# A change to a kernel

A Trainium2 kernel in raw Bass. Each change is traced through the code before it is run; then its result is given, and at the end why.

## The inputs

From the reference program:

~~~python
kernel_name = 'mk_conv_seq_d4_conv_nchw256_r4_36d872'
~~~

The reference program's inputs, by name, type and shape:

~~~text
x: float32 [4, 64, 16, 16]
L0_conv_Wq: float32 [32, 64]
L0_conv_bq: float32 [32]
L0_conv_Wk: float32 [32, 64]
L0_conv_bk: float32 [32]
L0_conv_Wv: float32 [64, 64]
L0_conv_bv: float32 [64]
L1_conv_Wf: float32 [8, 64]
L1_conv_bf: float32 [8]
L1_conv_Wg: float32 [8, 64]
L1_conv_bg: float32 [8]
L1_conv_Wh: float32 [64, 64]
L1_conv_bh: float32 [64]
L1_conv_gamma: float32 [1]
L2_conv_Wq: float32 [64, 64]
L2_conv_Wk: float32 [64, 64]
L2_conv_Wv: float32 [64, 64]
L2_conv_gamma: float32 [1]
L3_conv_gn_w: float32 [64]
L3_conv_gn_b: float32 [64]
L3_conv_qkv_w: float32 [192, 64]
L3_conv_qkv_b: float32 [192]
L3_conv_proj_w: float32 [64, 64]
L3_conv_proj_b: float32 [64]
L3_conv_gproj_w: float32 [64, 64]
L3_conv_gproj_b: float32 [64]
~~~

## The kernel

This version passes the check below.

~~~python
from contextlib import ExitStack
import numpy as np
import concourse.bass as bass
from concourse import mybir
B, C, N = 4, 64, 256
PAIRS = 2
P = 128
HALF = N // 2
HID0 = 32
HID1 = 8
HEADS, HD = 8, 8
GROUP = 2
KINDS1 = 4
KINDS3 = 3
Q_LOW = (2, 3)
K_LOW = (1, 3)
QUAD = 32
MAXROW = KINDS3 * HD
HPG = P // QUAD
EPS = 1e-5
GROUPS = [
    [("wq0", P), ("wk0", P), ("wv0", P), ("vb0", P), ("cols", 16)],
    [("ident", P), ("w1", P), ("wv1", P), ("vb1", P)],
    [("wq2", P), ("wk2", P), ("wv2", P), ("fold", C), ("gavg", P)],
    [("wq3", P), ("wk3", P), ("wv3", P), ("vb3", P), ("wg3", P), ("wp3", P)],
]
COLS = ["bq0", "bk0", "b1", "low1", "gamma1", "gamma2", "bq3", "bk3", "ones_rows", "keep_rows",
        "gn_w", "gn_b", "proj_b", "gproj_b"]
def places():
    at, where, spans = 0, {}, []
    for group in GROUPS:
        first = at
        for name, width in group:
            where[name] = (at, width)
            at += width
        spans.append((first, at))
    return where, spans, at
def l3_bank_a_items():
    order = [("proj", 0)]
    for s in range(4):
        order += [("score", s, j) for j in range(HPG)]
        if s < 3:
            order.append(("proj", s + 1))
        order.append(("aug", s))
        if s == 2:
            order.append(("turn", 0))
    order += [("turn", 1), ("back",), ("out",)]
    return order
def conv_attention_chain(nc: bass.Bass, x: bass.AP, pack: bass.AP, out: bass.AP):
    f32, f32r = mybir.dt.float32, mybir.dt.float32r
    ALU, ACT, AX = mybir.AluOpType, mybir.ActivationFunctionType, mybir.AxisListType
    where, spans, width = places()
    x_pairs = x.rearrange("(p b) c h w -> p (b c) (h w)", p=PAIRS)
    out_pairs = out.rearrange("(p b) c h w -> p (b c) (h w)", p=PAIRS)
    A_ORDER = l3_bank_a_items()
    A_ITEM = {item: n for n, item in enumerate(A_ORDER)}
    R = range(PAIRS)
    with ExitStack() as ctx:
        def sb(name, shape, dt=f32):
            return ctx.enter_context(nc.sbuf_tensor(name, shape, dt))
        def pair_sb(name, shape, dt=f32):
            return [sb(f"{name}{p}", shape, dt) for p in R]
        def pair_sem(name):
            return [ctx.enter_context(nc.semaphore(f"{name}{p}")) for p in R]
        W = sb("W", [P, width])
        def w(name):
            a, n = where[name]
            return W[:, a:a + n]
        def col(name):
            a = where["cols"][0] + COLS.index(name)
            return W[:, a:a + 1]
        ident = w("ident")
        ident_r = sb("ident_r", [P, P], f32r)
        low_bias1 = sb("low_bias1", [P, 1])
        X = pair_sb("X", [P, N])
        Qs = pair_sb("Q", [P, N])
        Ks = pair_sb("K", [P, N])
        V = pair_sb("V", [P, 2, P])
        VS = pair_sb("VS", [P, 2, P])
        M1 = pair_sb("M1", [P, N], f32r)
        F1 = pair_sb("F1", [C, N], f32r)
        G1 = pair_sb("G1", [C, N], f32r)
        NM = [[sb(f"NM{p}{b}", [P, 2]) for b in range(2)] for p in R]
        SUM = [[sb(f"SUM{p}{b}", [P, 2]) for b in range(2)] for p in R]
        RS = [[sb(f"RS{p}{b}", [P, 2]) for b in range(2)] for p in R]
        E = [[sb(f"E{p}{b}", [P, 2, N]) for b in range(2)] for p in R]
        ET = [[sb(f"ET{p}{b}", [P, 2, N]) for b in range(2)] for p in R]
        ST6 = pair_sb("ST6", [P, 6])
        MV = pair_sb("MV", [P, 2])
        GM = pair_sb("GM", [P, 8])
        half_pow = sb("half_pow", [P, 1])
        XN = pair_sb("XN", [P, N])
        QH, QL = pair_sb("QH", [P, N], f32r), pair_sb("QL", [P, N], f32r)
        KH, KL = pair_sb("KH", [P, N], f32r), pair_sb("KL", [P, N], f32r)
        sel = {k: sb(f"sel_{k}", [P, HEADS, QUAD], f32r) for k in ("qh", "ql", "kh", "kl")}
        QKS = [[sb(f"QKS{p}{i}", [P, 2, N], f32r) for i in range(2)] for p in R]
        QSA = pair_sb("QSA", [P, N], f32r)
        NM3 = pair_sb("NM3", [P, 2, HPG])
        AUGW = pair_sb("AUGW", [P, 2, P], f32r)
        E3 = [[[sb(f"E3{p}{i}{t}", [P, 2, 2, N]) for t in range(2)] for i in range(2)] for p in R]
        VA = [[sb(f"VA{p}{b}", [P, 2, HEADS, QUAD]) for b in range(2)] for p in R]
        OS = pair_sb("OS", [P, 2, N])
        R3 = pair_sb("R3", [P, 4, HPG])
        ON = pair_sb("ON", [P, 2, 2, C])
        OT = pair_sb("OT", [P, N])
        Y = pair_sb("Y", [P, N])
        PS = [ctx.enter_context(nc.psum_tensor(f"PS{p}", [P, 2048], f32)) for p in R]
        bank_a = [PS[p][:, 0:512] for p in R]
        bank_b = [PS[p][:, 512:1024] for p in R]
        bank_c = [PS[p][:, 1024:1536] for p in R]
        bank_d = [PS[p][:, 1536:2048] for p in R]
        bank_bc = [PS[p][:, 512:1536] for p in R]
        x_loaded = pair_sem("x_loaded")
        w_loaded = [ctx.enter_context(nc.semaphore(f"w_loaded{g}")) for g in range(len(GROUPS))]
        prep_vector = ctx.enter_context(nc.semaphore("prep_vector"))
        prep_pool = ctx.enter_context(nc.semaphore("prep_pool"))
        q_made, k_made, v_made = pair_sem("q_made"), pair_sem("k_made"), pair_sem("v_made")
        q_out, k_out, v_out = pair_sem("q_out"), pair_sem("k_out"), pair_sem("v_out")
        high_out = pair_sem("high_out")
        scores = pair_sem("scores")
        maxima = pair_sem("maxima")
        exps = pair_sem("exps")
        recips = pair_sem("recips")
        divided = pair_sem("divided")
        turned = pair_sem("turned")
        turned_out = pair_sem("turned_out")
        turned_out1 = pair_sem("turned_out1")
        mixed = pair_sem("mixed")
        x_new = pair_sem("x_new")
        stat = pair_sem("stat")
        group_mean, rstd, xn_out, gfeat_made = (pair_sem(n) for n in
                                                ("group_mean", "rstd", "xn_out", "gfeat_made"))
        q_high, q_low, k_high, k_low = (pair_sem(n) for n in ("q_high", "q_low", "k_high", "k_low"))
        a_full = pair_sem("a_full")
        maxima3, max_high = pair_sem("maxima3"), pair_sem("max_high")
        max_parts, aug_out = pair_sem("max_parts"), pair_sem("aug_out")
        stack_out = pair_sem("stack_out")
        scores3, exps3, mixed3 = pair_sem("scores3"), pair_sem("exps3"), pair_sem("mixed3")
        o_out, recips3, on_out, ot_out = (pair_sem(n) for n in ("o_out", "recips3", "on_out", "ot_out"))
        y_out, stored = pair_sem("y_out"), pair_sem("stored")
        block = ctx.enter_context(nc.Block())
        @block.sync
        def _(sp):
            sp.dma_start(X[0][:, :], x_pairs[0]).then_inc(x_loaded[0], 16)
            for g, (a, z) in enumerate(spans):
                sp.dma_start(W[:, a:z], pack[:, a:z]).then_inc(w_loaded[g], 16)
                if g == 0:
                    sp.dma_start(X[1][:, :], x_pairs[1]).then_inc(x_loaded[1], 16)
            for p in R:
                sp.wait_ge(y_out[p], 1)
                sp.dma_start(out_pairs[p], Y[p][:, :]).then_inc(stored[p], 16)
            for p in R:
                sp.wait_ge(stored[p], 16)
        @block.gpsimd
        def _(pool):
            for p in R:
                pool.memset(AUGW[p][:, :, :].bitcast(f32), 0.0).then_inc(prep_pool, 1)
                for b in range(2):
                    pool.memset(VA[p][b][:, :, :, :], 0.0).then_inc(prep_pool, 1)
            for k in sel:
                pool.memset(sel[k][:, :, :].bitcast(f32), 0.0).then_inc(prep_pool, 1)
            pool.memset(half_pow[:, :], -0.5).then_inc(prep_pool, 1)
            zeroed = 3 * PAIRS + len(sel) + 1
            pool.wait_ge(prep_pool, zeroed)
            for p in R:
                for b in range(2):
                    pool.memset(VA[p][b][:, :, :, HD:HD + 1], 1.0).then_inc(prep_pool, 1)
            pool.wait_ge(w_loaded[1], 16)
            pool.wait_ge(w_loaded[2], 16)
            pool.tensor_copy(ident_r[:, :], ident).then_inc(prep_pool, 1)
            fold = w("fold").rearrange("p (h d) -> p h d", d=HD)
            for side, low in (("q", Q_LOW), ("k", K_LOW)):
                for kind in range(KINDS3):
                    part = side + ("l" if kind in low else "h")
                    pool.tensor_copy(sel[part][:, :, kind * HD:(kind + 1) * HD], fold)\
                        .then_inc(prep_pool, 1)
            for p in R:
                pool.wait_ge(stat[p], 5)
                pool.tensor_tensor(GM[p][:, 3:4], GM[p][:, 2:3], half_pow[:, :], ALU.pow)\
                    .then_inc(rstd[p], 1)
        PREPARED = 3 * PAIRS + 4 + 1 + 2 * PAIRS + 1 + 2 * KINDS3
        @block.tensor
        def _(pe):
            def halves(t, rows, half):
                return t[rows, half * HALF:(half + 1) * HALF]
            def values(p, lhs, weights):
                for half in range(2):
                    mm = pe.matmul(bank_c[p][:, half * P:(half + 1) * P],
                                   lhs[:, half * HALF:(half + 1) * HALF], weights,
                                   start=True, stop=True)
                mm.then_inc(v_made[p], 1)
            def project(layer, p):
                if layer == 0:
                    pe.wait_ge(x_loaded[p], 16)
                    if p == 0:
                        pe.wait_ge(w_loaded[0], 16)
                else:
                    if p == 0:
                        pe.wait_ge(w_loaded[layer], 16)
                    pe.wait_ge(x_new[p], layer)
                if layer == 1:
                    pe.matmul(bank_a[p][:, 0:N], w("w1"), X[p][:, :], start=True, stop=True)\
                        .then_inc(q_made[p], 1)
                    values(p, X[p], w("wv1"))
                    return
                pe.matmul(bank_a[p][:, 0:N], w(f"wq{layer}"), X[p][:, :], start=True, stop=True)\
                    .then_inc(q_made[p], 1)
                pe.matmul(bank_b[p][:, 0:N], w(f"wk{layer}"), X[p][:, :], start=True, stop=True)\
                    .then_inc(k_made[p], 1)
                values(p, X[p], w(f"wv{layer}"))
            def score(layer, p):
                pe.wait_ge(q_out[p], layer + 1)
                pe.wait_ge(k_out[p], layer + 1)
                lhs, rhs = (F1[p], G1[p]) if layer == 1 else (Qs[p], Ks[p])
                k = QUAD if layer == 1 else C
                for b, bank in enumerate((bank_a[p], bank_b[p])):
                    rows = slice(b * k, b * k + k)
                    for half in range(2):
                        mm = pe.matmul(bank[:, half * N:(half + 1) * N], halves(lhs, rows, half),
                                       rhs[rows, :], start=True, stop=True)
                    mm.then_inc(scores[p], 1)
            def turn(layer, p):
                for b, bank in enumerate((bank_a[p], bank_b[p])):
                    pe.wait_ge(divided[p], 2 * layer + b + 1)
                    if layer == 0 and p == 0 and b == 0:
                        pe.wait_ge(w_loaded[1], 16)
                    for m in range(2):
                        for n in range(2):
                            tp = pe.transpose(bank[:, m * N + n * HALF:m * N + (n + 1) * HALF],
                                              E[p][b][:, n, m * HALF:(m + 1) * HALF], ident)
                    tp.then_inc(turned[p], 1)
            def mix(layer, p):
                pe.wait_ge(v_out[p], layer + 1)
                if layer == 1:
                    pe.wait_ge(divided[p], 4)
                else:
                    pe.wait_ge(turned_out[p], layer // 2 + 1)
                    pe.wait_ge(turned_out1[p], layer // 2 + 1)
                lhs, rhs = (VS[p], E[p]) if layer == 1 else (V[p], ET[p])
                for m in range(2):
                    for b in range(2):
                        mm = pe.matmul(bank_c[p][b * C:(b + 1) * C, 0:N],
                                       lhs[:, m, b * C:(b + 1) * C], rhs[b][:, m, :],
                                       start=(m == 0), stop=(m == 1))
                mm.then_inc(mixed[p], 1)
            for layer in range(3):
                project(layer, 0)
                if layer > 0:
                    mix(layer - 1, 1)
                score(layer, 0)
                project(layer, 1)
                if layer != 1:
                    turn(layer, 0)
                score(layer, 1)
                mix(layer, 0)
                if layer != 1:
                    turn(layer, 1)
            def group_means(p):
                pe.wait_ge(stat[p], 2)
                pe.matmul(bank_d[p][:, 0:2], w("gavg"), MV[p][:, :], start=True, stop=True)\
                    .then_inc(group_mean[p], 1)
            def project3(p):
                if p == 0:
                    pe.wait_ge(w_loaded[3], 16)
                pe.wait_ge(xn_out[p], 1)
                pe.matmul(bank_d[p][:, 0:1], w("wg3"), GM[p][:, 6:7], start=True, stop=True)\
                    .then_inc(gfeat_made[p], 1)
                pe.matmul(bank_a[p][:, 0:N], w("wq3"), XN[p][:, :], start=True, stop=True)\
                    .then_inc(q_made[p], 1)
                pe.matmul(bank_b[p][:, 0:N], w("wk3"), XN[p][:, :], start=True, stop=True)\
                    .then_inc(k_made[p], 1)
                values(p, XN[p], w("wv3"))
            def a_turn(p, item):
                if A_ITEM[item] > 0:
                    name, *at = A_ORDER[A_ITEM[item] - 1]
                    if name == "proj":
                        pe.wait_ge(stack_out[p], at[0] + 1)
                    elif name == "score":
                        pe.wait_ge(maxima3[p], 4 * at[0] + at[1] + 1)
                    elif name == "aug":
                        pe.wait_ge(aug_out[p], at[0] + 1)
                    elif name == "turn":
                        pe.wait_ge(on_out[p], at[0] + 1)
                    else:
                        pe.wait_ge(ot_out[p], 1)
            def stacks(s, p):
                b, g = divmod(s, 2)
                rows = slice(b * C, (b + 1) * C)
                a_turn(p, ("proj", s))
                if s == 0:
                    pe.wait_ge(prep_pool, PREPARED)
                    pe.wait_ge(q_low[p], 1)
                    pe.wait_ge(q_high[p], 1)
                    pe.wait_ge(k_high[p], 1)
                    pe.wait_ge(k_low[p], 1)
                for i, (side, hi, lo) in enumerate((("q", QH, QL), ("k", KH, KL))):
                    for part, t in (("h", hi), ("l", lo)):
                        lhs = sel[side + part][rows, g * HPG:(g + 1) * HPG, :]
                        mm = pe.matmul(bank_a[p][:, i * N:(i + 1) * N],
                                       lhs.rearrange("c h r -> c (h r)"), t[p][rows, :],
                                       start=(part == "h"), stop=(part == "l"))
                mm.then_inc(a_full[p], 1)
            def score3(s, j, p):
                a_turn(p, ("score", s, j))
                pe.wait_ge(stack_out[p], s + 1)
                t = QKS[p][s % 2]
                rows = slice(j * QUAD, j * QUAD + MAXROW)
                for half in range(2):
                    mm = pe.matmul(bank_a[p][:, half * N:(half + 1) * N],
                                   t[rows, 0, half * HALF:(half + 1) * HALF], t[rows, 1, :],
                                   start=True, stop=True)
                mm.then_inc(a_full[p], 1)
            def max_rows(s, p):
                a_turn(p, ("aug", s))
                pe.wait_ge(max_parts[p], s + 1)
                for half in range(2):
                    mm = pe.matmul(bank_a[p][:, half * HALF:(half + 1) * HALF],
                                   AUGW[p][:, half, :], ident_r[:, :], start=True, stop=True)
                mm.then_inc(a_full[p], 1)
            def score_t(s, two, p):
                i = 2 * s + two
                if i == 0:
                    pe.wait_ge(v_out[p], 4)
                else:
                    pe.wait_ge(exps3[p], i)
                if two == 0:
                    pe.wait_ge(aug_out[p], s + 1)
                for m in range(2):
                    for i in range(2):
                        j = 2 * two + i
                        rows = slice(j * QUAD, (j + 1) * QUAD)
                        to = (2 * i + m) * N
                        mm = pe.matmul(bank_bc[p][:, to:to + N],
                                       QKS[p][s % 2][rows, 1, m * HALF:(m + 1) * HALF],
                                       QSA[p][rows, :], start=True, stop=True)
                mm.then_inc(scores3[p], 1)
            def mix3(s, p):
                b, g = divmod(s, 2)
                pe.wait_ge(exps3[p], 2 * s + 2)
                if s == 2:
                    pe.wait_ge(o_out[p], 1)
                for m in range(2):
                    for j in range(HPG):
                        e = E3[p][s % 2][j // 2][:, j % 2, m, :]
                        mm = pe.matmul(bank_d[p][j * QUAD:(j + 1) * QUAD, g * N:(g + 1) * N],
                                       VA[p][b][:, m, g * HPG + j, :], e,
                                       start=(m == 0), stop=(m == 1))
                mm.then_inc(mixed3[p], 1)
            def turn3(b, p):
                a_turn(p, ("turn", b))
                pe.wait_ge(o_out[p], b + 1)
                for half in range(2):
                    for g in range(2):
                        i = 2 * half + g
                        tp = pe.transpose(bank_a[p][:, i * P:(i + 1) * P],
                                          OS[p][:, g, half * HALF:(half + 1) * HALF], ident)
                tp.then_inc(a_full[p], 1)
            def back3(p):
                a_turn(p, ("back",))
                pe.wait_ge(on_out[p], 2)
                for half in range(2):
                    tp = pe.transpose(bank_a[p][:, half * HALF:(half + 1) * HALF],
                                      ON[p][:, half, :, :].rearrange("q b c -> q (b c)"), ident)
                tp.then_inc(a_full[p], 1)
            def out3(p):
                a_turn(p, ("out",))
                pe.wait_ge(ot_out[p], 1)
                pe.matmul(bank_a[p][:, 0:N], w("wp3"), OT[p][:, :], start=True, stop=True)\
                    .then_inc(a_full[p], 1)
            group_means(0)
            mix(2, 1)
            project3(0)
            group_means(1)
            stacks(0, 0)
            project3(1)
            stacks(0, 1)
            for s in range(5):
                now, before = s < 4, s > 0
                for p in R:
                    if now:
                        score3(s, 0, p)
                    if before:
                        score_t(s - 1, 0, p)
                for p in R:
                    if now:
                        score3(s, 1, p)
                    if before:
                        score_t(s - 1, 1, p)
                for j in (2, 3):
                    for p in R:
                        if now:
                            score3(s, j, p)
                        if before and j == 3:
                            mix3(s - 1, p)
                for p in R:
                    if s < 3:
                        stacks(s + 1, p)
                    if now:
                        max_rows(s, p)
                if s == 2:
                    for p in R:
                        turn3(0, p)
            for step in (lambda p: turn3(1, p), back3, out3):
                for p in R:
                    step(p)
        @block.scalar
        def _(act):
            def queries(layer, p):
                if layer == 0 and p == 0:
                    act.wait_ge(prep_vector, 1)
                act.wait_ge(q_made[p], layer + 1)
                if layer == 0:
                    act.activation(Qs[p][:, :], bank_a[p][:, 0:N], ACT.Identity, bias=col("bq0"))\
                        .then_inc(q_out[p], 1)
                elif layer == 1:
                    act.activation(M1[p][:, :], bank_a[p][:, 0:N], ACT.Identity,
                                   bias=low_bias1[:, :], scale=col("low1")).then_inc(high_out[p], 1)
                else:
                    act.activation(Qs[p][:, :], bank_a[p][:, 0:N], ACT.Copy).then_inc(q_out[p], 1)
                    act.wait_ge(v_made[p], 3)
                    act.activation(V[p][:, :, :].rearrange("t h c -> t (h c)"), bank_c[p][:, 0:N],
                                   ACT.Copy).then_inc(v_out[p], 1)
            def exponents(layer, p):
                for b, bank in enumerate((bank_a[p], bank_b[p])):
                    act.wait_ge(maxima[p], 2 * layer + b + 1)
                    for half in range(2):
                        e = act.activation(E[p][b][:, half, :], bank[:, half * N:(half + 1) * N],
                                           ACT.Exp, bias=NM[p][b][:, half:half + 1],
                                           accum_out=SUM[p][b][:, half:half + 1])
                    e.then_inc(exps[p], 1)
            def turned_copy(layer, p):
                act.wait_ge(turned[p], 2 * (layer // 2) + 1)
                act.activation(ET[p][0][:, :, :].rearrange("m h n -> m (h n)"), bank_a[p][:, :],
                               ACT.Copy).then_inc(turned_out[p], 1)
            for layer in range(3):
                queries(layer, 0)
                exponents(layer, 0)
                queries(layer, 1)
                if layer != 1:
                    turned_copy(layer, 0)
                exponents(layer, 1)
                if layer != 1:
                    turned_copy(layer, 1)
            def high_parts(p):
                act.wait_ge(q_made[p], 4)
                act.activation(QH[p][:, :], bank_a[p][:, 0:N], ACT.Identity, bias=col("bq3"))\
                    .then_inc(q_high[p], 1)
                act.wait_ge(k_made[p], 3)
                act.wait_ge(stat[p], 11)
                act.activation(KH[p][:, :], bank_b[p][:, 0:N], ACT.Identity, bias=GM[p][:, 2:3])\
                    .then_inc(k_high[p], 1)
            def stack_copy(s, p):
                act.wait_ge(a_full[p], A_ITEM[("proj", s)] + 1)
                if s >= 2:
                    act.wait_ge(scores3[p], 2 * (s - 2) + 2)
                act.activation(QKS[p][s % 2][:, :, :].rearrange("r i n -> r (i n)"), bank_a[p][:, :],
                               ACT.Identity, bias=col("ones_rows"))\
                    .then_inc(stack_out[p], 1)
            def exps_t(s, two, p):
                act.wait_ge(scores3[p], 2 * s + two + 1)
                if s >= 2:
                    act.wait_ge(mixed3[p], s - 1)
                act.activation(E3[p][s % 2][two][:, :, :, :].rearrange("k j m q -> k (j m q)"),
                               bank_bc[p][:, :], ACT.Exp, scale=float(HD) ** -0.5)\
                    .then_inc(exps3[p], 1)
            def o_copy(b, p):
                act.wait_ge(mixed3[p], 2 * (b + 1))
                act.activation(OS[p][:, :, :].rearrange("r g n -> r (g n)"), bank_d[p][:, :],
                               ACT.Copy).then_inc(o_out[p], 1)
            for p in R:
                high_parts(p)
                stack_copy(0, p)
            for s in range(5):
                if s > 0:
                    for two in range(2):
                        for p in R:
                            exps_t(s - 1, two, p)
                if s in (2, 4):
                    for p in R:
                        o_copy(s // 2 - 1, p)
                if s < 3:
                    for p in R:
                        stack_copy(s + 1, p)
            for p in R:
                act.wait_ge(a_full[p], A_ITEM[("back",)] + 1)
                act.activation(OT[p][:, :], bank_a[p][:, 0:N], ACT.Copy).then_inc(ot_out[p], 1)
        @block.vector
        def _(dve):
            dve.wait_ge(w_loaded[0], 16)
            dve.tensor_tensor(low_bias1[:, :], col("b1"), col("low1"), ALU.mult)\
                .then_inc(prep_vector, 1)
            def keys_and_values(layer, p):
                if layer == 1:
                    dve.wait_ge(high_out[p], 1)
                    for dst, rows, done in ((F1, slice(0, C), q_out), (G1, slice(C, P), k_out)):
                        dve.scalar_tensor_tensor(dst[p][:, :], bank_a[p][rows, 0:N],
                                                 col("b1")[rows, :], M1[p][rows, :].bitcast(f32),
                                                 ALU.add, ALU.subtract).then_inc(done[p], 1)
                else:
                    dve.wait_ge(k_made[p], layer // 2 + 1)
                    if layer == 0:
                        dve.tensor_scalar(Ks[p][:, :], bank_b[p][:, 0:N], col("bk0"), None, ALU.add)\
                            .then_inc(k_out[p], 1)
                    else:
                        dve.tensor_copy(Ks[p][:, :], bank_b[p][:, 0:N]).then_inc(k_out[p], 1)
                if layer < 2:
                    dve.wait_ge(v_made[p], layer + 1)
                    bias = w(f"vb{layer}").unsqueeze(1).broadcast_to([P, 2, P])
                    dve.tensor_tensor(V[p][:, :, :], bank_c[p][:, 0:N].rearrange(
                        "t (h c) -> t h c", h=2), bias, ALU.add).then_inc(v_out[p], 1)
            def row_maxima(layer, p):
                for b, bank in enumerate((bank_a[p], bank_b[p])):
                    i = 2 * layer + b
                    dve.wait_ge(scores[p], i + 1)
                    dve.tensor_reduce(NM[p][b][:, :], bank.rearrange("r (h c) -> r h c", h=2), AX.X,
                                      ALU.max, negate=True).then_inc(maxima[p], 1)
            def divide(layer, p):
                for b in range(2):
                    i = 2 * layer + b
                    dve.wait_ge(exps[p], i + 1)
                    dve.reciprocal(RS[p][b][:, :], SUM[p][b][:, :]).then_inc(recips[p], 1)
                    dve.wait_ge(recips[p], i + 1)
                    if layer == 1:
                        cols = slice(b * C, (b + 1) * C)
                        dve.wait_ge(v_out[p], 2)
                        dve.tensor_tensor(VS[p][:, :, cols], V[p][:, :, cols],
                                          RS[p][b][:, :].unsqueeze(2).broadcast_to([P, 2, C]),
                                          ALU.mult).then_inc(divided[p], 1)
                    else:
                        for half in range(2):
                            d = dve.tensor_scalar(E[p][b][:, half, :], E[p][b][:, half, :],
                                                  RS[p][b][:, half:half + 1], None, ALU.mult)
                        d.then_inc(divided[p], 1)
            def turned_copy(layer, p):
                dve.wait_ge(turned[p], 2 * (layer // 2) + 2)
                dve.tensor_copy(ET[p][1][:, :, :].rearrange("m h n -> m (h n)"), bank_b[p][:, :])\
                    .then_inc(turned_out1[p], 1)
            def residual(layer, p):
                dve.wait_ge(mixed[p], layer + 1)
                if layer == 0:
                    dve.tensor_tensor(X[p][:, :], bank_c[p][:, 0:N], X[p][:, :], ALU.add)\
                        .then_inc(x_new[p], 1)
                else:
                    dve.scalar_tensor_tensor(X[p][:, :], bank_c[p][:, 0:N], col(f"gamma{layer}"),
                                             X[p][:, :], ALU.mult, ALU.add).then_inc(x_new[p], 1)
            for layer in range(3):
                keys_and_values(layer, 0)
                if layer > 0:
                    residual(layer - 1, 1)
                row_maxima(layer, 0)
                divide(layer, 0)
                keys_and_values(layer, 1)
                row_maxima(layer, 1)
                if layer != 1:
                    turned_copy(layer, 0)
                residual(layer, 0)
                divide(layer, 1)
                if layer != 1:
                    turned_copy(layer, 1)
            def small(p, n, ins):
                ins.then_inc(stat[p], 1)
                dve.wait_ge(stat[p], n)
            def statistics(p):
                dve.wait_ge(x_new[p], 3)
                small(p, 1, dve.bn_stats(ST6[p][:, :], X[p][:, :]))
                small(p, 2, dve.bn_aggr(MV[p][:, :], ST6[p][:, :]))
            def normalise(p):
                m = GM[p]
                dve.wait_ge(group_mean[p], 1)
                small(p, 3, dve.tensor_tensor(m[:, 0:1], bank_d[p][:, 0:1], MV[p][:, 0:1],
                                              ALU.subtract))
                small(p, 4, dve.tensor_tensor(m[:, 1:2], m[:, 0:1], m[:, 0:1], ALU.mult))
                small(p, 5, dve.scalar_tensor_tensor(m[:, 2:3], bank_d[p][:, 1:2], EPS, m[:, 1:2],
                                                     ALU.add, ALU.add))
                dve.wait_ge(rstd[p], 1)
                small(p, 6, dve.tensor_tensor(m[:, 4:5], m[:, 3:4], col("gn_w"), ALU.mult))
                small(p, 7, dve.tensor_tensor(m[:, 7:8], bank_d[p][:, 0:1], m[:, 4:5], ALU.mult))
                small(p, 8, dve.tensor_tensor(m[:, 5:6], col("gn_b"), m[:, 7:8], ALU.subtract))
                small(p, 9, dve.scalar_tensor_tensor(m[:, 6:7], MV[p][:, 0:1], m[:, 4:5],
                                                     m[:, 5:6], ALU.mult, ALU.add))
                dve.tensor_scalar(XN[p][:, :], X[p][:, :], m[:, 4:5], m[:, 5:6], ALU.mult, ALU.add)\
                    .then_inc(xn_out[p], 1)
            def global_feature(p):
                m = GM[p]
                dve.wait_ge(gfeat_made[p], 1)
                small(p, 10, dve.tensor_scalar(m[:, 0:1], bank_d[p][:, 0:1], col("gproj_b"), 0.1,
                                               ALU.add, ALU.mult))
                small(p, 11, dve.tensor_tensor(m[:, 2:3], m[:, 0:1], col("bk3"), ALU.add))
                small(p, 12, dve.tensor_tensor(m[:, 1:2], m[:, 0:1], col("proj_b"), ALU.add))
            def low_parts(p):
                dve.wait_ge(q_high[p], 1)
                dve.scalar_tensor_tensor(QL[p][:, :], bank_a[p][:, 0:N], col("bq3"),
                                         QH[p][:, :].bitcast(f32), ALU.add, ALU.subtract)\
                    .then_inc(q_low[p], 1)
                dve.wait_ge(k_high[p], 1)
                dve.scalar_tensor_tensor(KL[p][:, :], bank_b[p][:, 0:N], GM[p][:, 2:3],
                                         KH[p][:, :].bitcast(f32), ALU.add, ALU.subtract)\
                    .then_inc(k_low[p], 1)
            def values3(p):
                dve.wait_ge(v_made[p], 4)
                if p == 0:
                    dve.wait_ge(prep_pool, PREPARED)
                for b in range(2):
                    src = bank_c[p][:, 0:N].rearrange("t (h b e d) -> t h b e d", h=2, b=2, d=HD)
                    bias = w("vb3")[:, 0:C].rearrange("t (e d) -> t e d", d=HD)
                    v = dve.tensor_tensor(VA[p][b][:, :, :, 0:HD], src[:, :, b],
                                          bias.unsqueeze(1).broadcast_to([P, 2, HEADS, HD]), ALU.add)
                v.then_inc(v_out[p], 1)
            def maxima_of(s, j, p):
                dve.wait_ge(a_full[p], A_ITEM[("score", s, j)] + 1)
                dve.tensor_reduce(NM3[p][:, :, j], bank_a[p].rearrange("q (h k) -> q h k", h=2),
                                  AX.X, ALU.max, negate=True).then_inc(maxima3[p], 1)
            def parts_of_maxima(s, p):
                dve.wait_ge(maxima3[p], 4 * s + 4)
                to = AUGW[p][:, :, :].rearrange("q h (j r) -> q h j r", r=QUAD)
                dve.tensor_copy(to[:, :, :, MAXROW], NM3[p][:, :, :]).then_inc(max_high[p], 1)
                dve.wait_ge(max_high[p], s + 1)
                dve.tensor_tensor(to[:, :, :, MAXROW + 1], NM3[p][:, :, :],
                                  to[:, :, :, MAXROW].bitcast(f32), ALU.subtract)\
                    .then_inc(max_parts[p], 1)
            def add_max_rows(s, p):
                dve.wait_ge(a_full[p], A_ITEM[("aug", s)] + 1)
                if s > 0:
                    dve.wait_ge(scores3[p], 2 * s)
                dve.scalar_tensor_tensor(QSA[p][:, :], QKS[p][s % 2][:, 0, :].bitcast(f32),
                                         col("keep_rows"), bank_a[p][:, 0:N], ALU.mult, ALU.add)\
                    .then_inc(aug_out[p], 1)
            def divide3(b, p):
                item = A_ITEM[("turn", b)]
                dve.wait_ge(a_full[p], item + 1)
                src = bank_a[p].rearrange("q (i j r) -> q i j r", i=4, r=QUAD)
                dve.reciprocal(R3[p][:, :, :], src[:, :, :, HD]).then_inc(recips3[p], 1)
                dve.wait_ge(recips3[p], b + 1)
                for half in range(2):
                    d = dve.tensor_tensor(
                        ON[p][:, half, b, :].rearrange("q (i j d) -> q i j d", i=2, d=HD),
                        src[:, 2 * half:2 * half + 2, :, 0:HD],
                        R3[p][:, 2 * half:2 * half + 2, :].unsqueeze(3).broadcast_to([P, 2, HPG, HD]),
                        ALU.mult)
                d.then_inc(on_out[p], 1)
            statistics(0)
            residual(2, 1)
            normalise(0)
            statistics(1)
            global_feature(0)
            low_parts(0)
            values3(0)
            normalise(1)
            global_feature(1)
            low_parts(1)
            values3(1)
            for s in range(4):
                for j in range(HPG):
                    for p in R:
                        maxima_of(s, j, p)
                for p in R:
                    parts_of_maxima(s, p)
                for p in R:
                    add_max_rows(s, p)
                if s == 2:
                    for p in R:
                        divide3(0, p)
            for p in R:
                divide3(1, p)
            for p in R:
                dve.wait_ge(a_full[p], A_ITEM[("out",)] + 1)
                dve.scalar_tensor_tensor(Y[p][:, :], bank_a[p][:, 0:N], GM[p][:, 1:2], X[p][:, :],
                                         ALU.add, ALU.add).then_inc(y_out[p], 1)
def packed(i):
    where, _, width = places()
    pack = np.zeros((P, width), np.float32)
    def put(name, t):
        a, n = where[name]
        pack[:t.shape[0], a:a + t.shape[1]] = t
    def both(name, wt):
        a, _ = where[name]
        for b in range(2):
            pack[b * C:(b + 1) * C, a + b * C:a + b * C + wt.shape[1]] = wt
    def column(name, v):
        pack[:, where["cols"][0] + COLS.index(name)] = v
    both("wq0", i["L0_conv_Wq"].T)
    both("wk0", i["L0_conv_Wk"].T)
    both("wv0", i["L0_conv_Wv"].T)
    both("wv1", i["L1_conv_Wh"].T)
    both("wq2", i["L2_conv_Wq"].T)
    both("wk2", i["L2_conv_Wk"].T)
    both("wv2", i["L2_conv_Wv"].T)
    qkv, qkv_b = i["L3_conv_qkv_w"], i["L3_conv_qkv_b"]
    both("wq3", qkv[0:C].T)
    both("wk3", qkv[C:2 * C].T)
    both("wv3", qkv[2 * C:3 * C].T)
    both("wg3", i["L3_conv_gproj_w"].T)
    both("wp3", i["L3_conv_proj_w"].T)
    a, _ = where["w1"]
    for side, name in enumerate(("L1_conv_Wf", "L1_conv_Wg")):
        for b in range(2):
            at = a + side * C + b * KINDS1 * HID1
            pack[b * C:(b + 1) * C, at:at + KINDS1 * HID1] = np.tile(i[name].T, (1, KINDS1))
    for name, v in (("vb0", i["L0_conv_bv"]), ("vb1", i["L1_conv_bh"]), ("vb3", qkv_b[2 * C:])):
        put(name, np.tile(v, (P, 2)))
    pad = np.zeros(C - HID0, np.float32)
    column("bq0", np.tile(np.concatenate([i["L0_conv_bq"], pad]), 2))
    column("bk0", np.tile(np.concatenate([i["L0_conv_bk"], pad]), 2))
    column("b1", np.concatenate([np.tile(i["L1_conv_bf"], 2 * KINDS1),
                                 np.tile(i["L1_conv_bg"], 2 * KINDS1)]))
    column("gamma1", i["L1_conv_gamma"][0])
    column("gamma2", i["L2_conv_gamma"][0])
    column("bq3", np.tile(qkv_b[0:C], 2))
    column("bk3", np.tile(qkv_b[C:2 * C], 2))
    for name, v in (("gn_w", i["L3_conv_gn_w"]), ("gn_b", i["L3_conv_gn_b"]),
                    ("proj_b", i["L3_conv_proj_b"]), ("gproj_b", i["L3_conv_gproj_b"])):
        column(name, np.tile(v, 2))
    rows = np.arange(P)
    column("low1", np.concatenate([np.isin(rows[:C] // HID1 % KINDS1, Q_LOW),
                                   np.isin(rows[:C] // HID1 % KINDS1, K_LOW)]))
    column("ones_rows", (rows % QUAD == MAXROW) | (rows % QUAD == MAXROW + 1))
    column("keep_rows", rows % QUAD < MAXROW)
    put("ident", np.eye(P))
    put("fold", np.eye(C)[rows % C])
    put("gavg", (rows[:, None] // GROUP == rows[None, :] // GROUP) / GROUP)
    return pack
def kernel(**inputs):
    import concourse.bacc as bacc
    from concourse.bass_utils import run_bass_kernel_spmd
    inputs = {k: np.asarray(v) for k, v in inputs.items()}
    arrays = {"x": np.ascontiguousarray(inputs["x"]), "pack": packed(inputs)}
    nc = bacc.Bacc("TRN2", target_bir_lowering=False, num_devices=1)
    args = [nc.dram_tensor(n, a.shape, mybir.dt.from_np(a.dtype), kind="ExternalInput").ap()
            for n, a in arrays.items()]
    args.append(nc.dram_tensor("out", (B, C, 16, 16), mybir.dt.float32, kind="ExternalOutput").ap())
    conv_attention_chain(nc, *args)
    return run_bass_kernel_spmd(nc, [arrays], core_ids=[0]).results[0]["out"]
~~~

## The check

Each version is built for the chip and then run in the instruction-level simulator with its race detector on. The run must end, and the outputs must be finite and agree with the reference within bounds. A version can fail by a data race, a semaphore race, a deadlock, NaN or inf, wrong values, a read of memory that it has not written, or a refusal by the build. The simulator fills memory that was never written with NaN and refuses most reads of bytes that still belong to an earlier tile. The race detector takes semaphore waits and drains, with what follows from them, as order. Queue order serves between TensorE's matmuls and transposes, except in the row-tile case below; on another engine it does not order a compute instruction's write after an earlier compute instruction's read, whatever the distance. It also counts as data races, when nothing orders them, two engines on one PSUM bank and 32-partition quadrant, reads included; two matmuls from different row tiles of one tiling mode into one bank and quadrant; and two Pool instructions in which different Q7 cores both read or both write the same 16 partitions, the cores being counted from each operand's start partition. A wait on an engine's compute instruction covers its earlier compute instructions. Most reads of SBUF or PSUM bytes last written under another tensor's name are refused, padding included.

## Change 1, to the kernel above

~~~diff
--- before.py
+++ after.py
@@ -21,10 +21,10 @@
 GROUPS = [
     [("wq0", P), ("wk0", P), ("wv0", P), ("vb0", P), ("cols", 16)],
     [("ident", P), ("w1", P), ("wv1", P), ("vb1", P)],
-    [("wq2", P), ("wk2", P), ("wv2", P), ("fold", C), ("gavg", P)],
+    [("wq2", P), ("wk2", P), ("wv2", P), ("fold", C), ("gavg", P), ("heads", HPG)],
     [("wq3", P), ("wk3", P), ("wv3", P), ("vb3", P), ("wg3", P), ("wp3", P)],
 ]
-COLS = ["bq0", "bk0", "b1", "low1", "gamma1", "gamma2", "bq3", "bk3", "ones_rows", "keep_rows",
+COLS = ["bq0", "bk0", "b1", "low1", "gamma1", "gamma2", "bq3", "bk3", "ones_rows",
         "gn_w", "gn_b", "proj_b", "gproj_b"]
 def places():
     at, where, spans = 0, {}, []
@@ -74,7 +74,7 @@
         low_bias1 = sb("low_bias1", [P, 1])
         X = pair_sb("X", [P, N])
         Qs = pair_sb("Q", [P, N])
-        Ks = pair_sb("K", [P, N])
+        Ks = pair_sb("K", [P, 2, N])
         V = pair_sb("V", [P, 2, P])
         VS = pair_sb("VS", [P, 2, P])
         M1 = pair_sb("M1", [P, N], f32r)
@@ -94,6 +94,7 @@
         KH, KL = pair_sb("KH", [P, N], f32r), pair_sb("KL", [P, N], f32r)
         sel = {k: sb(f"sel_{k}", [P, HEADS, QUAD], f32r) for k in ("qh", "ql", "kh", "kl")}
         QKS = [[sb(f"QKS{p}{i}", [P, 2, N], f32r) for i in range(2)] for p in R]
+        KM = [[sb(f"KM{p}{i}", [P, HPG, N], f32r) for i in range(2)] for p in R]
         QSA = pair_sb("QSA", [P, N], f32r)
         NM3 = pair_sb("NM3", [P, 2, HPG])
         AUGW = pair_sb("AUGW", [P, 2, P], f32r)
@@ -134,7 +135,7 @@
         a_full = pair_sem("a_full")
         maxima3, max_high = pair_sem("maxima3"), pair_sem("max_high")
         max_parts, aug_out = pair_sem("max_parts"), pair_sem("aug_out")
-        stack_out = pair_sem("stack_out")
+        stack_out, km_out = pair_sem("stack_out"), pair_sem("km_out")
         scores3, exps3, mixed3 = pair_sem("scores3"), pair_sem("exps3"), pair_sem("mixed3")
         o_out, recips3, on_out, ot_out = (pair_sem(n) for n in ("o_out", "recips3", "on_out", "ot_out"))
         y_out, stored = pair_sem("y_out"), pair_sem("stored")
@@ -151,8 +152,13 @@
                 sp.dma_start(out_pairs[p], Y[p][:, :]).then_inc(stored[p], 16)
             for p in R:
                 sp.wait_ge(stored[p], 16)
+        ZEROED = 5 * PAIRS + len(sel) + 1
+        PREPARED = ZEROED + 2 * PAIRS + 1 + 2 * KINDS3
         @block.gpsimd
         def _(pool):
+            for p in R:
+                for b in range(2):
+                    pool.memset(Ks[p][(1 - b) * C:(2 - b) * C, b, :], 0.0).then_inc(prep_pool, 1)
             for p in R:
                 pool.memset(AUGW[p][:, :, :].bitcast(f32), 0.0).then_inc(prep_pool, 1)
                 for b in range(2):
@@ -160,8 +166,7 @@
             for k in sel:
                 pool.memset(sel[k][:, :, :].bitcast(f32), 0.0).then_inc(prep_pool, 1)
             pool.memset(half_pow[:, :], -0.5).then_inc(prep_pool, 1)
-            zeroed = 3 * PAIRS + len(sel) + 1
-            pool.wait_ge(prep_pool, zeroed)
+            pool.wait_ge(prep_pool, ZEROED)
             for p in R:
                 for b in range(2):
                     pool.memset(VA[p][b][:, :, :, HD:HD + 1], 1.0).then_inc(prep_pool, 1)
@@ -178,7 +183,16 @@
                 pool.wait_ge(stat[p], 5)
                 pool.tensor_tensor(GM[p][:, 3:4], GM[p][:, 2:3], half_pow[:, :], ALU.pow)\
                     .then_inc(rstd[p], 1)
-        PREPARED = 3 * PAIRS + 4 + 1 + 2 * PAIRS + 1 + 2 * KINDS3
+            for s in range(4):
+                for p in R:
+                    pool.wait_ge(stack_out[p], 2 * s + 2)
+                    if s >= 2:
+                        pool.wait_ge(scores3[p], 2 * (s - 2) + 2)
+                    pool.tensor_tensor(
+                        KM[p][s % 2][:, :, :],
+                        QKS[p][s % 2][:, 1:2, :].bitcast(f32).broadcast_to([P, HPG, N]),
+                        w("heads").unsqueeze(2).broadcast_to([P, HPG, N]), ALU.mult)\
+                        .then_inc(km_out[p], 1)
         @block.tensor
         def _(pe):
             def halves(t, rows, half):
@@ -211,13 +225,18 @@
             def score(layer, p):
                 pe.wait_ge(q_out[p], layer + 1)
                 pe.wait_ge(k_out[p], layer + 1)
-                lhs, rhs = (F1[p], G1[p]) if layer == 1 else (Qs[p], Ks[p])
-                k = QUAD if layer == 1 else C
+                if layer == 0 and p == 0:
+                    pe.wait_ge(prep_pool, ZEROED)
                 for b, bank in enumerate((bank_a[p], bank_b[p])):
-                    rows = slice(b * k, b * k + k)
+                    if layer == 1:
+                        rows = slice(b * QUAD, (b + 1) * QUAD)
+                        lhs, rhs = F1[p], G1[p][rows, :]
+                    else:
+                        rows = slice(0, P)
+                        lhs, rhs = Qs[p], Ks[p][:, b, :]
                     for half in range(2):
                         mm = pe.matmul(bank[:, half * N:(half + 1) * N], halves(lhs, rows, half),
-                                       rhs[rows, :], start=True, stop=True)
+                                       rhs, start=True, stop=True)
                     mm.then_inc(scores[p], 1)
             def turn(layer, p):
                 for b, bank in enumerate((bank_a[p], bank_b[p])):
@@ -274,7 +293,7 @@
                 if A_ITEM[item] > 0:
                     name, *at = A_ORDER[A_ITEM[item] - 1]
                     if name == "proj":
-                        pe.wait_ge(stack_out[p], at[0] + 1)
+                        pe.wait_ge(stack_out[p], 2 * at[0] + 2)
                     elif name == "score":
                         pe.wait_ge(maxima3[p], 4 * at[0] + at[1] + 1)
                     elif name == "aug":
@@ -302,13 +321,11 @@
                 mm.then_inc(a_full[p], 1)
             def score3(s, j, p):
                 a_turn(p, ("score", s, j))
-                pe.wait_ge(stack_out[p], s + 1)
-                t = QKS[p][s % 2]
-                rows = slice(j * QUAD, j * QUAD + MAXROW)
+                pe.wait_ge(km_out[p], s + 1)
                 for half in range(2):
                     mm = pe.matmul(bank_a[p][:, half * N:(half + 1) * N],
-                                   t[rows, 0, half * HALF:(half + 1) * HALF], t[rows, 1, :],
-                                   start=True, stop=True)
+                                   QKS[p][s % 2][:, 0, half * HALF:(half + 1) * HALF],
+                                   KM[p][s % 2][:, j, :], start=True, stop=True)
                 mm.then_inc(a_full[p], 1)
             def max_rows(s, p):
                 a_turn(p, ("aug", s))
@@ -327,12 +344,10 @@
                     pe.wait_ge(aug_out[p], s + 1)
                 for m in range(2):
                     for i in range(2):
-                        j = 2 * two + i
-                        rows = slice(j * QUAD, (j + 1) * QUAD)
                         to = (2 * i + m) * N
                         mm = pe.matmul(bank_bc[p][:, to:to + N],
-                                       QKS[p][s % 2][rows, 1, m * HALF:(m + 1) * HALF],
-                                       QSA[p][rows, :], start=True, stop=True)
+                                       KM[p][s % 2][:, 2 * two + i, m * HALF:(m + 1) * HALF],
+                                       QSA[p][:, :], start=True, stop=True)
                 mm.then_inc(scores3[p], 1)
             def mix3(s, p):
                 b, g = divmod(s, 2)
@@ -453,8 +468,9 @@
                 act.wait_ge(a_full[p], A_ITEM[("proj", s)] + 1)
                 if s >= 2:
                     act.wait_ge(scores3[p], 2 * (s - 2) + 2)
-                act.activation(QKS[p][s % 2][:, :, :].rearrange("r i n -> r (i n)"), bank_a[p][:, :],
-                               ACT.Identity, bias=col("ones_rows"))\
+                act.activation(QKS[p][s % 2][:, 1, :], bank_a[p][:, N:2 * N], ACT.Identity,
+                               bias=col("ones_rows")).then_inc(stack_out[p], 1)
+                act.activation(QKS[p][s % 2][:, 0, :], bank_a[p][:, 0:N], ACT.Copy)\
                     .then_inc(stack_out[p], 1)
             def exps_t(s, two, p):
                 act.wait_ge(scores3[p], 2 * s + two + 1)
@@ -498,11 +514,14 @@
                                                  ALU.add, ALU.subtract).then_inc(done[p], 1)
                 else:
                     dve.wait_ge(k_made[p], layer // 2 + 1)
-                    if layer == 0:
-                        dve.tensor_scalar(Ks[p][:, :], bank_b[p][:, 0:N], col("bk0"), None, ALU.add)\
-                            .then_inc(k_out[p], 1)
-                    else:
-                        dve.tensor_copy(Ks[p][:, :], bank_b[p][:, 0:N]).then_inc(k_out[p], 1)
+                    for b in range(2):
+                        rows = slice(b * C, (b + 1) * C)
+                        if layer == 0:
+                            k = dve.tensor_scalar(Ks[p][rows, b, :], bank_b[p][rows, 0:N],
+                                                  col("bk0")[rows, :], None, ALU.add)
+                        else:
+                            k = dve.tensor_copy(Ks[p][rows, b, :], bank_b[p][rows, 0:N])
+                    k.then_inc(k_out[p], 1)
                 if layer < 2:
                     dve.wait_ge(v_made[p], layer + 1)
                     bias = w(f"vb{layer}").unsqueeze(1).broadcast_to([P, 2, P])
@@ -622,8 +641,8 @@
                 dve.wait_ge(a_full[p], A_ITEM[("aug", s)] + 1)
                 if s > 0:
                     dve.wait_ge(scores3[p], 2 * s)
-                dve.scalar_tensor_tensor(QSA[p][:, :], QKS[p][s % 2][:, 0, :].bitcast(f32),
-                                         col("keep_rows"), bank_a[p][:, 0:N], ALU.mult, ALU.add)\
+                dve.tensor_tensor(QSA[p][:, :], QKS[p][s % 2][:, 0, :].bitcast(f32),
+                                  bank_a[p][:, 0:N], ALU.add)\
                     .then_inc(aug_out[p], 1)
             def divide3(b, p):
                 item = A_ITEM[("turn", b)]
@@ -714,7 +733,7 @@
     column("low1", np.concatenate([np.isin(rows[:C] // HID1 % KINDS1, Q_LOW),
                                    np.isin(rows[:C] // HID1 % KINDS1, K_LOW)]))
     column("ones_rows", (rows % QUAD == MAXROW) | (rows % QUAD == MAXROW + 1))
-    column("keep_rows", rows % QUAD < MAXROW)
+    put("heads", rows[:, None] // QUAD == np.arange(HPG))
     put("ident", np.eye(P))
     put("fold", np.eye(C)[rows % C])
     put("gavg", (rows[:, None] // GROUP == rows[None, :] // GROUP) / GROUP)
~~~

### Trace

1. The hunks, in order.
- `heads` ([128,4]) joins weight group 2 (`w_loaded[2]`); `keep_rows` leaves `COLS`.
- `Ks` becomes [128,2,256]; `KM[p][i]` is new, [128,4,256] float32r; `km_out` is new.
- `ZEROED`, `PREPARED`: new `prep_pool` counts; four new Pool memsets of `Ks` halves.
- New Pool loop: writes `KM` from `QKS[:,1]` times `heads`; waits `stack_out`, `scores3`; raises `km_out`.
- `score`: layers 0 and 2 contract over 128 rows against `Ks[p][:, b, :]`, into banks a and b.
- `a_turn` waits `stack_out >= 2s+2`.
- `score3`: waits `km_out`, 128 rows, bank a.
- `score_t`: 128 rows, `KM` stationary, banks b and c.
- `stack_copy`: two activations, `stack_out` rises twice per `s`.
- `keys_and_values`: writes `Ks[p][rows, b, :]` per `b`.
- `add_max_rows`: plain add, without `keep_rows`.
- `packed`: fills `heads`.

2. Do the `prep_pool` counts agree? Memsets before the first wait: `Ks` 2×2 = 4, `AUGW` and `VA` 3×2 = 6, `sel` 4, `half_pow` 1, total 15. `ZEROED = 5*2 + 4 + 1 = 15`. After it come 4 `VA` memsets, 1 `ident_r` copy and 6 `sel` copies, giving 26; `PREPARED = 15 + 4 + 1 + 6 = 26`. Only Pool raises the semaphore, and it passes 15 only after Pool's own wait. Both constants match.

3. `Ks`, written and read. Pool zeroes rows 64:128 of `b=0` and rows 0:64 of `b=1`. VectorE writes rows 0:64 of `b=0` and rows 64:128 of `b=1`. These bytes are disjoint, and together they cover the tensor. Consecutive memsets touch different columns or tensors, so no two share bytes. Does TensorE read the zeros too early? `pe.wait_ge(prep_pool, ZEROED)` stands in `score(0, 0)`, the first reader, and holds back all later TensorE work. The data half is covered by `k_out >= layer+1`, raised once per layer by the last of the two VectorE writes. In each write the input, scalar and output start on the same partition (0 or 64). The layer 2 rewrite follows `k_made >= 2`, a TensorE instruction later than the layer 0 scores. `Qs` is written on all 128 rows by `queries`, so the product with the zero rows is finite and the sum keeps sample `b` alone. No fault here.

4. `stack_out` and bank a. After `stack_copy(s)` the value is 2, 4, 6, 8 for `s` = 0 to 3. The item after `("proj", 0)` is `("score", 0, 0)` and waits 2; the item after `("proj", 1)` is `("aug", 0)` and waits 4; after `("proj", 3)`, `("aug", 2)` waits 8. Each covers both ScalarE reads of bank a. Pool waits `2s+2`, the same values. The two activations write different halves of `QKS`. The old wait `stack_out >= s+1` in `score3` is gone; the read of `QKS[:,0]` now follows `km_out >= s+1`, whose instruction followed `stack_out >= 2s+2`. The chain holds.

5. Reuse of `KM` and `QKS` slots. `KM[p][0]` is rewritten at `s=2` after `scores3 >= 2`, the last matmul of `score_t(0, 1)`, which comes after every `score3(0, j)` on TensorE. At `s=3` the wait is 4, `score_t(1, 1)`. Is Pool's read of `QKS[p][0][:,1]` at `s=0` finished before `stack_copy(2)` rewrites it? That copy waits `scores3 >= 2`; `score_t(0, 1)` follows `score3(0, 0)`, which waited `km_out >= 1`. VectorE's read of `QKS[:,0]` is covered because `score_t(0, 0)` waits `aug_out >= 1`. `score_t(s)` reads `KM` after `score3(s, 0)` has waited for it. `heads` is read after `pool.wait_ge(w_loaded[2], 16)`. All ordered.

6. Can the waits form a cycle? Pool first runs `rstd` for `p=0` and `p=1`, then `KM`. `stat[1] >= 5` needs `group_means(1)`, which TensorE issues before `stacks(0, 0)`, and VectorE's `low_parts(0)` and `values3(0)`, which need only `high_parts(0)`, `project3(0)` and `PREPARED`. None needs `km_out`. `score3(0, 0, 0)` needs `stack_copy(0, 0)`, which needs `stacks(0, 0)`, already issued. For `s=1`, `stacks(1, p)` is issued in trip 0; ScalarE runs `stack_copy(1, p)` in its trip 0 for both pairs before any `exps_t`. For `s=2`, `stack_copy(2, p)` follows `exps_t(0, ·)` and needs `scores3 >= 2` and `stacks(2, p)`, all in TensorE's trip 1. `s=3` is the same one trip later, with `o_copy(0)` needing `mix3(1)` of trip 2. Every wait is met by earlier work.

7. Values of layer 3. In each 32-row quadrant `sel` fills columns 0:24 and leaves 24:32 zero, so rows 24:32 of both stacks are zero. The key half gets ones on rows 24 and 25; the query half, now a plain copy, keeps zeros there. `KM[:, j]` is the key half masked to quadrant `j` (`rows // QUAD == j`); multiplying by 0 or 1 changes no kept value. `score3` therefore sums the 24 rows of head `j`, plus zero times one. `QSA` is the query half plus the negated maxima on rows 24 and 25, which `keep_rows` had produced by clearing the ones. `score_t` with `KM[:, 2*two+i]` gives key·query minus maximum. Column indices after `ones_rows` shift alike in `col` and `column`. The arithmetic is unchanged.

8. Row tiles and banks. `score3`, `score_t` and layers 0 and 2 of `score` now span all 128 rows, so queue order serves among them. Each output is 256 columns inside one bank; offsets 0, 512, 256, 768 in `bank_bc`. Layer 1 is as before. Fewer row-tile pairs remain.

9. Legality of the Pool `tensor_tensor`. All operands are in SBUF, start at partition 0 and cover 128 partitions, so every Q7 core keeps its own partitions across neighbouring instructions; its neighbours write other tensors. Shapes are [128,4,256] throughout, and both broadcasts are zero steps along the free dimensions. Both operands of the matmuls are float32r, written under that type. The kernel's Pool copies into `ident_r` and `sel` show a float32r output on that engine; whether `tensor_tensor` on Pool accepts one, and zero-step inputs, the Trainium skill does not say. This stays open as a build risk.

10. Space. Growth per partition is 4×4 KiB for `KM` and 2 KiB for `Ks`. Per pair the large tensors come to about 16 KiB (`E3`), 8 (`E`, `ET`), 4 (`QKS`), 4 (`VA`), 8 (`KM`), 2 each for `Ks` and `OS`, and about 18 for the rest: 62 KiB. Two pairs, `W` at about 9.3 KiB and `sel` at 4 KiB give about 138 KiB, far below the roughly 208 KiB usable by the Trainium skill's "SBUF — State Buffer".

11. Forecast. No race, cycle or wrong value follows from the printed lines. The riskiest new access is the Pool rewrite of `KM[p][s % 2]` against TensorE's reads, closed by `pool.wait_ge(scores3[p], 2 * (s - 2) + 2)`. What remains is a possible refusal of the Pool instruction in step 9. The version should pass.

Verdict before the run: it passes the check (chance of passing: 80 in 100).

### Result

The version failed with a data race.

~~~text
RaceCondition: Serialization hazard (Pool instruction with Q7 core 0 writing SBUF partitions 64-79 then Pool instruction with Q7 core 4 writing SBUF partitions 64-79): the earlier instruction is Pool instruction #7 and engine Pool is only synchronized with Pool instructions through #4 when the current instruction issues; two Q7 cores both reading, or both writing, the same 16 SBUF partitions at the same time can corrupt data and hang the Pool engine (seen on trn2 hardware). Make the Pool engine wait for the earlier instruction's completion before it issues the current one.
Earlier instruction:
I-68 :  PL Memset out=[dt.float32@K1_set+32768:[[512, 64], [1, 256]]] mode=Const constant=0  update:S[prep_pool]++1
Current instruction:
I-70 :  PL Memset out=[dt.float32@AUGW0_set:[[256, 128], [1, 256]]] mode=Const constant=0  update:S[prep_pool]++1
~~~

## Trying a fix

The message pairs Pool instruction #7, I-68, with the current one, I-70. I-68 writes `K1_set+32768`, 64 rows of 256: with 512 elements per row that is partition 64, the new memset of `Ks[1]` for `b=0`. Cores are counted from the operand's start partition, so core 0 writes 64-79. I-70 is the `AUGW[0]` memset over 128 rows from partition 0, so core 4 writes 64-79. Disjoint bytes do not help, and Pool has waited for nothing in between. The change's `Ks` memset line set this off; its `p=0`, `b=0` twin conflicts alike. The four `Ks` memsets agree among themselves. A repair must make Pool wait for all four before `AUGW`. Zeroing all 128 rows instead would overlap VectorE's data writes and need another wait there.

~~~diff
--- before.py
+++ after.py
@@ -160,4 +160,5 @@
                 for b in range(2):
                     pool.memset(Ks[p][(1 - b) * C:(2 - b) * C, b, :], 0.0).then_inc(prep_pool, 1)
+            pool.wait_ge(prep_pool, 2 * PAIRS)
             for p in R:
                 pool.memset(AUGW[p][:, :, :].bitcast(f32), 0.0).then_inc(prep_pool, 1)
~~~

Only Pool raises `prep_pool`, and exactly four increments precede the new wait for 4, so it is met and every later increment is ordered after it. No count changes: `ZEROED` stays 15 and `PREPARED` 26. Every later Pool instruction starts at partition 0, so its cores match. No space is added and no cycle arises. The remaining risk is a fault in the `KM` loop or the split `stack_copy` that this early stop hid. Chance of passing: 88 in 100.

The patched version passed the check.

The run confirms that the wait removes the reported race and that no second fault lay behind it; the patched version was not run on a chip. It cures the fault and keeps the whole change. It gives up the overlap of the `Ks` memsets with the zeroing that follows. The sentence "A repair must make Pool wait for all four before `AUGW`." is too strict: a wait for 3 would also do, since the third memset is the last that starts at partition 64 and the fourth has the same cores as `AUGW` on its partitions.

## Why change 1 failed

The check's description gives the rule: Q7 cores are counted from each operand's start partition, and two Pool instructions in which different cores write the same 16 partitions are a race when nothing orders them, whatever the bytes. In the passing kernel every Pool operand starts at partition 0, so each core keeps its partitions.

The message says the pattern can corrupt data and hang Pool on trn2. The Trainium skill's "GPSIMD Engine Reference" agrees that consecutive Pool instructions are no barrier between cores.

The trace in hindsight. Step 3's conclusion, "No fault here.", is false. Its sentence "Consecutive memsets touch different columns or tensors, so no two share bytes." is true of the bytes, but the step tested the Pool memsets for shared bytes only and assumed that disjoint bytes need no order. The same step had already written down "Pool zeroes rows 64:128 of `b=0`", which is where the numbering of the cores had to begin. Step 9 applied the rule on cores, but only to the `KM` `tensor_tensor`. Step 11's "No race" fell with step 3. The counts in step 2 (15 and 26) are right, and the patched version leaves them alone. The open build risk of step 9 did not materialise: the patch does not touch that instruction, and the patched version passed the check.

To carry over. When a change adds a Pool instruction, number the Q7 cores from each operand's start partition and compare it, writes with writes and reads with reads, with every Pool instruction that no wait orders against it. Different cores on the same 16 partitions need such a wait or an explicit drain; operands that all start at the same partition do not, unless they share bytes that one of them writes. Disjoint bytes or different tensors do not close that check.
